# A change to a kernel

A Trainium2 kernel in raw Bass. Each change is traced through the code before it is run; then its result is given, and at the end why.

## The inputs

The reference program's inputs, by name, type and shape:

~~~text
x: float32 [4, 256, 256]
itok_BxS_13_99985: int32 [4, 256]
ctx_2048: float32 [4, 256, 256]
mask_1xSxS2_ff0: float32 [1, 256, 256]
L0_ffn_w1: float32 [1024, 256]
L0_ffn_w2: float32 [256, 1024]
L1_xattn_Wq: float32 [256, 2048]
L1_xattn_bq: float32 [2048]
L1_xattn_Wk: float32 [256, 512]
L1_xattn_bk: float32 [512]
L1_xattn_Wv: float32 [256, 512]
L1_xattn_bv: float32 [512]
L1_xattn_Wo: float32 [2048, 256]
L1_xattn_qn_w: float32 [128]
L1_xattn_kn_w: float32 [128]
L1_ffn_gate_w: float32 [256, 32]
L1_ffn_wg: float32 [32, 256, 96]
L1_ffn_wu: float32 [32, 256, 96]
L1_ffn_wd: float32 [32, 96, 256]
L1_ffn_sg: float32 [256, 192]
L1_ffn_su: float32 [256, 192]
L1_ffn_sd: float32 [192, 256]
~~~

## The kernel

This version passes the check below. Parts that the changes do not touch are left out, as marked.

~~~python
from contextlib import ExitStack
import concourse.bass as bass
from concourse import mybir
F32 = mybir.dt.float32
F32R = mybir.dt.float32r
BF16 = mybir.dt.bfloat16
I32 = mybir.dt.int32
ALU = mybir.AluOpType
ACT = mybir.ActivationFunctionType
AX = mybir.AxisListType
P = 128
MAGIC = 12582912.0
def build_program(nc, x, itok, ctx_in, mask_in, w1, w2, Wq, bq, Wk, bk, Wv, bv, Wo, qn_w, kn_w,
                  gate_w, wg, wu, wd, sg, su, sd, out):
    B, S, D = x.shape
    T = B * S
    NT = T // P
    ND = D // P
    NE0 = ctx_in.shape[0]
    SPAN = 12500 // NE0
    FF = w1.shape[0]
    NF = FF // P
# ... lines 23 to 26 left out
    NE, _, FE = wg.shape
    FS = sg.shape[1]
    TOPK = 6
    HALF = T // 2
    NHALF = 2
    LN_EPS, Q_EPS, RMS_EPS = 1e-5, 1e-5, 1e-6
    with ExitStack() as ctx:
# ... lines 34 to 38 left out
        x_sb = sb("x_sb", [P, NT, D])
        xn = sb("xn", [P, NT, D])
# ... lines 41 to 45 left out
        identb = sb("identb", [P, P], BF16)
        ones = sb("ones", [P, P])
        neg_half = sb("neg_half", [P, 2])
# ... lines 49 to 62 left out
        ps = ctx.enter_context(nc.psum_tensor("ps", [P, 8, 512], F32))
        psb = ps[:, :, :].rearrange("p a b -> p (a b)").bitcast(BF16).rearrange("p (a b) -> p a b", a=8)
# ... lines 65 to 75 left out
        k_ss = sb("k_ss", [P, 2])
# ... lines 77 to 89 left out
        sc = sb("sc", [P, 4, 2, S])
# ... lines 91 to 99 left out
        ctx_sb = sb("ctx_sb", [P, NT, D])
        itok_sb = sb("itok_sb", [P, T], I32)
        emask = sb("emask", [P, NE0, T], BF16)
        m_s = sb("m_s", [P, 2, HALF])
        m_t = sb("m_t", [P, 2, HALF])
        m_h = sb("m_h", [P, 3, HALF], F32R)
        m_l = sb("m_l", [P, 3, HALF], F32R)
        w1_sb = sb("w1_sb", [P, NF, D])
        w2_sb = sb("w2_sb", [P, ND, FF])
# ... lines 109 to 111 left out
        wirms = sb("wirms", [P, 2])
        w1_q = sb("w1_q", [P, NF, D], BF16)
        w2_q = sb("w2_q", [P, ND, FF], BF16)
        w1T = sb("w1T", [P, ND, FF], BF16)
        w2T = sb("w2T", [P, NF, D], BF16)
        amax = sb("amax", [P, NT])
# ... lines 118 to 127 stand in the diff
        h_q = m_s[:, :, :].rearrange("p a b -> p (a b)").bitcast(BF16).rearrange("p (a b) -> p a b", a=2)
        hT = m_t[:, :, :].rearrange("p a b -> p (a b)").bitcast(BF16).rearrange("p (a f t) -> p a f t", a=2, f=NF)
        hmax = sb("hmax", [P, NT])
        hrec = sb("hrec", [P, NT])
# ... lines 132 to 134 left out
        layer0.close()
        EG = 4
        GF = EG * FE
        JT = GF // P
# ... lines 139 to 145 stand in the diff
        comb = [[w[:, :, :].bitcast(F32).rearrange("p a b -> p (a b)") for w in ws]
                for ws in ((wq_h, wq_l, wo_h), (wo_l, wq_r, wo_r))]
        wg_r = sb("wg_r", [P, ND, GF])
        wu_r = sb("wu_r", [P, ND, GF])
        wd_r = sb("wd_r", [P, JT, D])
# ... lines 151 to 154 left out
        wd_h = sb("wd_h", [P, 2, JT, D], F32R)
        wd_l = sb("wd_l", [P, 2, JT, D], F32R)
        e_s = sb("e_s", [P, 2, HALF])
        e_h, e_l = (c[:, :, :].rearrange("p a b -> p (a b)")[:, 0:3 * HALF].rearrange("p (a b) -> p a b", a=3)
# ... lines 159 to 162 left out
        sd_r = sb("sd_r", [FSH, NS, D])
# ... lines 164 to 172 left out
        yT = xn[:, :, :].rearrange("p a b -> p (a b)").rearrange("p (d t) -> p d t", d=ND)
        load = {n: sem("ld_" + n) for n in ("x0", "x1", "ctx0", "ctx1", "itok", "w1", "w2", "small", "bkv", "knq", "mask", "gate",
# ... lines 175 to 179 left out
        stat_ready = sem("stat_ready")
# ... lines 181 to 184 left out
        xT_lo = sem("xT_lo")
        ctxT_ps = sem("ctxT_ps")
        ctxT_hi = sem("ctxT_hi")
        ctxT_lo = sem("ctxT_lo")
        emask_made = sem("emask_made")
# ... lines 190 to 195 left out
        down_done = sem("down_done")
# ... lines 197 to 201 left out
        wT_ps = sem("wT_ps")
        wT_ready = sem("wT_ready")
        xq_ready = sem("xq_ready")
# ... lines 205 to 276 left out
        act_scale_ready = sem("act_scale_ready")
        x_scale_ready = sem("x_scale_ready")
        x_rounded = sem("x_rounded")
        x_integers = sem("x_integers")
        h_scale_ready = sem("h_scale_ready")
        h_rounded = sem("h_rounded")
        w_round = sem("w_round")
        pool_waits = sem("pool_waits")
        act_waits = sem("act_waits")
        NPAIR = NT // 2
        XT_BANKS = ((0, 1, 2, 3), (0, 2, 3, 4), (1, 1, 1, 3))
        CTX_UNITS = NHALF * ND
        def three(pe, dst, wh, wl, vh, vl, start, stop, **kw):
# ... lines 290 to 295 stand in the diff
        FIRST = LAG_WO
        UPG = JT * NHALF
        UNITS = 2 * UPG
# ... lines 299 to 313 left out
        def _(sp):
            x_v = x.rearrange("b (t p) d -> p (b t) d", p=P)
            for n in range(NHALF):
                sp.dma_start(x_sb[:, n * NT // 2:(n + 1) * NT // 2, :],
                             x_v[:, n * NT // 2:(n + 1) * NT // 2, :]).then_inc(load[f"x{n}"], 16)
            ctx_v = ctx_in.rearrange("b (t p) d -> p (b t) d", p=P)
            for n in range(NHALF):
                sp.dma_start(ctx_sb[:, n * NT // 2:(n + 1) * NT // 2, :],
                             ctx_v[:, n * NT // 2:(n + 1) * NT // 2, :]).then_inc(load[f"ctx{n}"], 16)
            sp.dma_start(itok_sb[:, :], itok.rearrange("b s -> (b s)").unsqueeze(0).broadcast_to([P, T])).then_inc(load["itok"], 16)
            sp.dma_start(w1_sb[:, :, :], w1.rearrange("(t p) d -> p t d", p=P)).then_inc(load["w1"], 16)
            sp.dma_start(w2_sb[:, :, :], w2.rearrange("(t p) d -> p t d", p=P)).then_inc(load["w2"], 16)
# ... lines 326 to 375 left out
            with sp.Fori(1, NG // 2) as i:
                for slot in range(2):
                    sp.wait_ge(moe_split, 6 * (2 * i + slot))
                    load_experts(2 * i + slot)
                    sp.wait_ge(e_comb, NS * NHALF + (2 * i + slot - 1) * UPG)
                    load_combine(2 * i + slot, slot)
            out_v = out.rearrange("b (t p) d -> p (b t) d", p=P)
            for n in range(NT // 2):
                sp.wait_ge(out_ready, n + 1)
                sp.dma_start(out_v[:, 2 * n:2 * n + 2, :], x_sb[:, 2 * n:2 * n + 2, :]).then_inc(stored, 16)
# ... lines 386 to 407 left out
        def _(pool):
            step = [0]
            def link(ins):
                step[0] += 1
                ins.then_inc(pool_step, 1)
                pool.wait_ge(pool_step, step[0])
# ... lines 414 to 419 left out
            pool.tensor_copy(identb[:, :], ident[:, :])
            pool.memset(neg_magic[:, :], -MAGIC).then_inc(consts_made, 1)
            pool.wait_ge(consts_made, 1)
            def norm_scale(n, c):
                pool.wait_ge(stat_ready, n * NPAIR + c + 1)
                pool.tensor_tensor(rstd[:, 2 * c:2 * c + 2], veps[:, 2 * c:2 * c + 2], neg_half[:, 0:2],
                                   ALU.pow).then_inc(rstd_ready, 1)
# ... lines 427 to 431 left out
            def first_weights(n):
# ... lines 433 to 435 left out
                elif n == 1:
# ... lines 437 to 439 left out
                    pool.tensor_tensor(knq[:, :], knq[:, :], qnb, ALU.mult).then_inc(knq_made, 1)
                elif n < 2 + G:
# ... lines 442 to 446 left out
                elif n < 2 + G + len(WO_EARLY):
                    h = n - 2 - G
                    if h == 0:
                        pool.wait_ge(load["wo"], 16)
# ... lines 451 to 461 stand in the diff
                    pool.wait_ge(wme_ready, 1)
                    pool.tensor_tensor(wrms[:, :], wme[:, :], neg_half[:, 0:2], ALU.pow)
# ... lines 464 to 477 stand in the diff
                pool.wait_ge(h_scale_ready, t + 1)
                pool.tensor_scalar(h_slots[t % HS], h_slots[t % HS], hscl[:, t:t + 1], MAGIC, ALU.mult, ALU.add).then_inc(h_rounded, 1)
                pool.wait_ge(h_rounded, t + 1)
                if t >= 2:
                    pool.wait_ge(hT_ps, t - 1)
                pool.tensor_scalar(h_q[:, t % 2, :], h_slots[t % HS], 1.0, -MAGIC, ALU.mult, ALU.add).then_inc(h_integers, 1)
            norm_scale(2, 0)
# ... lines 485 to 488 left out
            def attention(i, k, last):
                def live(j):
                    return j >= 0 and not (last and j >= NSTEP)
                if last and added_batch(k - 2) is not None:
                    norm_scale(3, added_batch(k - 2))
                j = k - LAG_EXP
                if live(j):
                    wait_alone(pool, s_inv, NSTEP * i + j + 1, pool_waits)
                    for t in range(2):
                        pool.tensor_scalar(sc[:, j % 4, t, :], sc[:, j % 4, t, :], einv[:, j % 2, t:t + 1], 1.0,
                                           ALU.mult, ALU.mult).then_inc(s_normed, 1)
                j = k - LAG_Q
                if live(j):
                    pool.wait_ge(q_ve_ready, NSTEP * i + j + 1)
                    pool.tensor_tensor(q_rs[:, j % 2, :], q_ve[:, j % 2, :], neg_half[:, 0:2], ALU.pow).then_inc(q_rs_ready, 1)
                b = kv_batch(k - 2)
                if b is not None and not (last and b >= B):
                    pool.wait_ge(k_ve_ready, B * i + b + 1)
                    pool.tensor_tensor(k_rs[:, :], k_ve[:, :], neg_half[:, 0:2], ALU.pow).then_inc(k_rs_ready, 1)
                b = kv_batch(k - 3)
                if b is not None and not (last and b >= B):
# ... lines 510 to 570 left out
            def split_group(g, slot):
                wait_alone(pool, load["moe"], (g + 1) * 16 * (2 * ND + 1), pool_waits)
                wait_alone(pool, e_down, (g - 1) * UPG + NS * NHALF, pool_waits)
# ... lines 574 to 580 left out
        def _(pe):
            def norm_transposes(m, c):
                pe.wait_ge(xn_ready, m * NPAIR + c + 1)
                for d in range(ND):
                    for t in range(2):
                        last = pe.transpose(ps[:, XT_BANKS[m][c], (2 * d + t) * P:(2 * d + t + 1) * P],
                                            xn[:, 2 * c + t, d * P:(d + 1) * P], ident[:, :])
                last.then_inc(xT_ps, 1)
            def keep_warm(n, bank):
                for _ in range(n):
                    pe.matmul(ps[:, bank, :].rearrange("p (a b) -> p a b", b=P), identb[:, :],
                              identb[:, :].unsqueeze(1).broadcast_to([P, 512 // P, P]), start=True, stop=True)
            pe.wait_ge(consts_made, 1)
            keep_warm(14, 7)
            for n in range(NHALF):
                for c in range(2 * n, 2 * n + 2):
                    norm_transposes(0, c)
                pe.wait_ge(load[f"ctx{n}"], 16)
                for d in range(ND):
                    for t in range(NT // 2):
                        last = pe.transpose(ps[:, 4 + ND * n + d, t * P:(t + 1) * P],
# ... lines 602 to 611 stand in the diff
                    pe.wait_ge(wme_ready, 1)
                    pe.wait_ge(small_ready, 1)
                col = slice(e * D + f * P, e * D + (f + 1) * P)
                for d in range(ND):
                    last = three(pe, ps[:, u % 4, :], ctxT_h[:, d, col], ctxT_l[:, d, col],
                                 xT_h[:, d, n * HALF:(n + 1) * HALF], xT_l[:, d, n * HALF:(n + 1) * HALF],
# ... lines 618 to 627 stand in the diff
                                 m_h[:, u % 3, t * P:(t + 1) * P], m_l[:, u % 3, t * P:(t + 1) * P],
                                 ctxT_h[:, f, e * D:(e + 1) * D], ctxT_l[:, f, e * D:(e + 1) * D],
                                 e == 0 and f == 0 and tile % 2 == 0, e == NE0 - 1 and f == ND - 1,
                                 skip_group_check=True)
                last.then_inc(down_done, 1)
            for u in range(units + M_LAG):
                if u < units:
                    up(u)
                if u == WSS_UNIT:
                    pe.wait_ge(gated, WSS_UNIT - 2)
                    pe.wait_ge(wss_ready, 2)
                    pe.wait_ge(load["small"], 48)
                    pe.transpose(ps[:, WSS_BANK, P:P + NH + 2], smalls[:, :], ident[0:NH + 2, 0:NH + 2])
# ... lines 641 to 651 stand in the diff
                    for d in range(ND):
                        last = pe.transpose(psb[:, 2 + h, f * D + d * P:f * D + (d + 1) * P],
                                            w2_q[:, d, (h * NF // 2 + f) * P:(h * NF // 2 + f + 1) * P], identb[:, :])
# ... lines 655 to 660 stand in the diff
                                            xq[:, 2 * c + t, d * P:(d + 1) * P], identb[:, :])
                last.then_inc(xqT_ps, 1)
            def ffn_up(t):
# ... lines 664 to 669 stand in the diff
                                         w1T[:, d, h * 512:(h + 1) * 512], start=(d == 0), stop=(d == ND - 1))
                last.then_inc(h_ps, 1)
            def ffn_transpose(t):
                pe.wait_ge(hq_ready, t + 1)
                if t >= 2:
                    pe.wait_ge(hT_ready, t - 1)
                for f in range(NF):
                    last = pe.transpose(psb[:, 4 + t % 2, f * P:(f + 1) * P], h_q[:, t % 2, f * P:(f + 1) * P], identb[:, :])
                last.then_inc(hT_ps, 1)
            def ffn_down(t):
# ... lines 680 to 682 left out
                for f in range(NF):
                    last = pe.matmul(ps[:, 6 + t % 2, 0:D], hT[:, t % 2, f, :], w2T[:, f, :], start=(f == 0), stop=(f == NF - 1))
                last.then_inc(y_ps, 1)
            def attention(i, k, last_turn):
# ... lines 687 to 689 left out
                if 0 <= k < NPAIR:
                    pe.wait_ge(xT_lo, NPAIR + k + 1)
                if last_turn and k > NSTEP + LAG_Q:
                    if k == NSTEP + LAG_Q + 1:
                        pe.wait_ge(q_ve_ready, NSTEP * NKV)
                    keep_warm(4, 0)
# ... lines 696 to 770 left out
                if b is not None and not (last_turn and b >= B):
# ... lines 772 to 775 left out
                    tok = (b % B) * S
                    for t in range(2):
                        for d in range(ND):
                            last = three(pe, ps[:, 1, t * 2 * HD:(t + 1) * 2 * HD],
                                         ctxT_h[:, d, tok + t * P:tok + (t + 1) * P], ctxT_l[:, d, tok + t * P:tok + (t + 1) * P],
# ... lines 781 to 783 left out
                if last_turn and c is not None:
                    if c == 0:
                        pe.wait_ge(kT_lo, B * NKV)
                    else:
                        pe.wait_ge(xT_lo, 2 * NPAIR + c)
# ... lines 789 to 791 left out
            def gate(c):
                pe.wait_ge(xT_lo, 2 * NPAIR + c + 1)
                if c == 0:
                    pe.wait_ge(gw_split, 1)
                    pe.wait_ge(s_scaled, NSTEP * NKV - 1)
                for t in range(2 * c, 2 * c + 2):
                    for d in range(ND):
                        last = three(pe, ps[:, 2, t * NE:(t + 1) * NE], xT_h[:, d, t * P:(t + 1) * P],
                                     xT_l[:, d, t * P:(t + 1) * P], gw_h[:, d, :], gw_l[:, d, :], d == 0, d == ND - 1)
                last.then_inc(gate_ps, 1)
            pe.wait_ge(wT_ready, 4)
            keep_warm(12, 0)
            quantised_transposes(0)
            ffn_up(0)
            quantised_transposes(1)
            ffn_up(1)
            quantised_transposes(2)
            ffn_up(2)
# ... lines 810 to 826 left out
            def shared_up(u):
                f, n = u // NHALF, u % NHALF
                tok = slice(n * HALF, (n + 1) * HALF)
                if u == 0:
                    pe.wait_ge(xT_lo, 2 * NPAIR + 3)
# ... lines 832 to 835 left out
                for m, done in ((0, eg_ps), (1, eu_ps)):
                    for d in range(ND):
                        last = three(pe, ps[0:FSH, 2 * (u % 2) + m, :], sgu_h[:, m, d, f * FSH:(f + 1) * FSH],
                                     sgu_l[:, m, d, f * FSH:(f + 1) * FSH], xT_h[:, d, tok], xT_l[:, d, tok], d == 0, d == ND - 1)
# ... lines 840 to 865 left out
            def experts(i, k, last_turn):
                u0 = UNITS * i + SU
                if not (last_turn and k >= UNITS):
                    slot, f, n = k // UPG % 2, k % UPG // NHALF, k % NHALF
                    tok = slice(n * HALF, (n + 1) * HALF)
# ... lines 871 to 873 left out
                    for m, wh, wl, done in ((0, wg_h, wg_l, eg_ps), (1, wu_h, wu_l, eu_ps)):
                        for d in range(ND):
                            last = three(pe, ps[:, 2 * (k % 2) + m, :], wh[:, slot, d, f * P:(f + 1) * P],
                                         wl[:, slot, d, f * P:(f + 1) * P], xT_h[:, d, tok], xT_l[:, d, tok],
# ... lines 878 to 880 left out
                if j >= 0:
                    slot, f, n = j // UPG % 2, j % UPG // NHALF, j % NHALF
                    pe.wait_ge(e_lo, u0 + j + 1)
                    for d in range(ND):
                        last = three(pe, ps[:, 4 + ND * n + d, :], wd_h[:, slot, f, d * P:(d + 1) * P],
                                     wd_l[:, slot, f, d * P:(d + 1) * P], e_h[:, j % 3, :], e_l[:, j % 3, :],
                                     False, last_turn and j >= UNITS - NHALF, skip_group_check=True)
                    last.then_inc(e_down, 1)
            run_experts(pe, experts)
            for n in range(NT // 2):
                pe.wait_ge(yT_ready, ND * (n // 2 + 1))
                for t in range(2):
                    for d in range(ND):
                        last = pe.transpose(ps[:, n, t * D + d * P:t * D + (d + 1) * P],
# ... lines 895 to 897 left out
        def _(act):
            act.wait_ge(consts_made, 1)
            act.activation(k_ss[:, :], neg_half[:, :], ACT.Silu)
            def norm_high(m, c):
                act.wait_ge(xT_ps, m * NPAIR + c + 1)
                act.activation(xT_h[:, :, 2 * c * P:2 * (c + 1) * P],
                               ps[:, XT_BANKS[m][c], :].rearrange("p (d t) -> p d t", d=ND), ACT.Copy).then_inc(xT_hi, 1)
            for n in range(NHALF):
                for c in range(2 * n, 2 * n + 2):
                    norm_high(0, c)
# ... lines 908 to 914 stand in the diff
                    act.wait_ge(down_done, u - 2)
                act.activation(m_h[:, u % 3, :], m_t[:, u % 2, :], ACT.Copy).then_inc(m_hi, 1)
            for u in range(units):
# ... lines 918 to 921 left out
                if u == 1:
                    act.wait_ge(load["w1"], 16)
                    act.activation(w1_q[:, :, :], w1_sb[:, :, :], ACT.Square, accum_out=wss[:, 0:1]).then_inc(wss_ready, 1)
                if u == 3:
                    act.wait_ge(load["w2"], 16)
                    act.activation(w2_q[:, :, :], w2_sb[:, :, :], ACT.Square, accum_out=wss[:, 1:2]).then_inc(wss_ready, 1)
                if u == WSS_UNIT:
                    act.wait_ge(wme_ready, 1)
                    act.activation(bqT[:, :], ps[:, WSS_BANK, P:P + NH], ACT.Copy).then_inc(small_ready, 1)
# ... lines 931 to 942 stand in the diff
                act.wait_ge(x_rounded, c + 1)
                act.activation(xq[:, 2 * c:2 * c + 2, :], xn[:, 2 * c:2 * c + 2, :], ACT.Identity,
                               bias=neg_magic[:, 0:1]).then_inc(x_integers, 1)
            def quantised_copy(c):
                act.wait_ge(xqT_ps, c + 1)
                act.activation(xqT[:, :, 2 * c * P:2 * (c + 1) * P],
                               psb[:, 4 + c, 0:2 * ND * P].rearrange("p (d t) -> p d t", d=ND), ACT.Copy).then_inc(xqT_ready, 1)
            def hidden(t):
                act.wait_ge(h_ps, t + 1)
                if t % 2 == 0:
                    act.wait_ge(act_scale_ready, t // 2 + 1)
                if t >= HS:
                    act.wait_ge(h_integers, t - HS + 1)
                act.activation(h_slots[t % HS], ps[:, 2 * (t % 2):2 * (t % 2) + 2, :].rearrange("p a b -> p (a b)"),
                               ACT.Gelu, scale=adeq[:, t:t + 1]).then_inc(h_ready, 1)
            def hT_copy(t):
# ... lines 959 to 961 left out
                act.activation(hT[:, t % 2, :, :].rearrange("p a b -> p (a b)"), psb[:, 4 + t % 2, :], ACT.Copy).then_inc(hT_ready, 1)
            def attention(i, k, last_turn):
# ... lines 964 to 977 left out
                if live(j):
                    act.wait_ge(s_max, g + j + 1)
                    for t in range(2):
                        last = act.activation(sc[:, j % 4, t, :], sc[:, j % 4, t, :], ACT.Exp, bias=nmax[:, j % 2, t:t + 1],
# ... lines 982 to 984 left out
                if b is not None and not (last_turn and b >= B):
                    act.wait_ge(kT_ps, B * i + b + 1)
                    act.activation(kT_h[:, b % B, :], ps[:, 1, 0:S], ACT.Copy).then_inc(kT_hi, 1)
                b = kv_batch(k - 2)
                if b is not None and not (last_turn and b >= B):
                    act.wait_ge(kv_biased, B * i + b + 1)
                    for t in range(2):
                        last = act.activation(k_sq[:, t, :], kv_sb[:, t, 0:HD], ACT.Square, accum_out=k_ss[:, t:t + 1])
                    last.then_inc(k_squared, 1)
                j = k - LAG_T
                if live(j):
# ... lines 996 to 998 left out
                    act.activation(pT_h[:, j % 2, :, :].rearrange("p a b -> p (a b)"), ps[:, 4 + j % 2, :], ACT.Copy).then_inc(pT_hi, 1)
                j = k - LAG_PV
                if live(j):
                    act.wait_ge(o_ps, g + j + 1)
                    act.activation(oT_h[:, j % 2, :], ps[:, 6, 0:S], ACT.Copy).then_inc(o_hi, 1)
                b = kv_batch(k - 2)
                if b is not None and not (last_turn and b >= B):
                    act.activation(v_h[:, b % B, :, :], kv_sb[:, :, HD:2 * HD], ACT.Copy).then_inc(v_hi, 1)
                if last_turn and added_batch(k - 3) is not None:
                    norm_high(2, added_batch(k - 3))
                if k == KV_SPLIT - 1 and not last_turn:
# ... lines 1010 to 1021 stand in the diff
                hT_copy(t)
                if t == NT - 3:
                    attention(0, 2 - KV_LEAD, False)
# ... lines 1025 to 1031 left out
            SU = NS * NHALF
            for u in range(SU + 1):
# ... lines 1034 to 1038 left out
                if u >= 1:
# ... lines 1040 to 1043 left out
                    act.activation(e_h[0:FSH, j % 3, :], e_s[0:FSH, j % 2, :], ACT.Copy).then_inc(e_hi, 1)
                if u == SU - 2:
                    act.wait_ge(cT_ps, 1)
                    act.activation(cT[:, :], ps[0:NE, 6:8, :].rearrange("p a b -> p (a b)"), ACT.Copy).then_inc(cT_ready, 1)
            def experts(i, k, last_turn):
                u0 = UNITS * i + SU
                j = k - 1
                if j >= 0 and not (last_turn and j >= UNITS):
                    act.wait_ge(e_comb, u0 + j + 1)
                    act.wait_ge(e_down, u0 + j - 2)
                    act.activation(e_h[:, j % 3, :], e_s[:, j % 2, :], ACT.Copy).then_inc(e_hi, 1)
# ... lines 1055 to 1059 left out
            for n in range(NHALF):
                act.wait_ge(e_down, NG * UPG + SU - 1 + n)
                for d in range(ND):
                    act.activation(yT[:, d, n * HALF:(n + 1) * HALF], ps[:, 4 + ND * n + d, :], ACT.Copy).then_inc(yT_ready, 1)
        @block.vector
        def _(dve):
            step = [0]
            def mark(ins):
                step[0] += 1
                ins.then_inc(dve_step, 1)
                return step[0]
            def after(n):
                dve.wait_ge(dve_step, n)
            def link(ins):
                after(mark(ins))
            def stats(t):
                return dve.bn_stats(stat6[:, t, :], x_sb[:, t, :])
            def mean_variance(t):
                return dve.bn_aggr(mv[:, t, :], stat6[:, t, :])
            def variance_eps(c):
                dve.tensor_scalar(veps[:, 2 * c:2 * c + 2], mv[:, 2 * c:2 * c + 2, 1], LN_EPS, None, ALU.add).then_inc(stat_ready, 1)
            def pair_stats(c):
                stats(2 * c)
                link(stats(2 * c + 1))
                mean_variance(2 * c)
                link(mean_variance(2 * c + 1))
                variance_eps(c)
            def norm(n, c):
                dve.wait_ge(rstd_ready, n * NPAIR + c + 1)
                for t in range(2 * c, 2 * c + 2):
                    last = dve.tensor_scalar(xn[:, t, :], x_sb[:, t, :], mv[:, t, 0:1], rstd[:, t:t + 1],
                                             ALU.subtract, ALU.mult)
                return last
# ... lines 1093 to 1095 left out
            def norm_low(m, c):
                dve.wait_ge(xT_hi, m * NPAIR + c + 1)
                tok = slice(2 * c * P, 2 * (c + 1) * P)
                dve.tensor_tensor(xT_l[:, :, tok], ps[:, XT_BANKS[m][c], :].rearrange("p (d t) -> p d t", d=ND),
                                  xT_h[:, :, tok].bitcast(F32), ALU.subtract).then_inc(xT_lo, 1)
            for c in range(NPAIR):
                if c % 2 == 0:
                    dve.wait_ge(load[f"x{c // 2}"], 16)
# ... lines 1104 to 1119 stand in the diff
                n, d = c // ND, c % ND
                tok = slice(n * HALF, (n + 1) * HALF)
                dve.wait_ge(ctxT_hi, c + 1)
                dve.tensor_tensor(ctxT_l[:, d, tok], ps[:, 4 + c, :], ctxT_h[:, d, tok].bitcast(F32),
                                  ALU.subtract).then_inc(ctxT_lo, 1)
            for c in range(2):
                norm_low(0, c)
            for c in range(ND):
                ctx_low(c)
# ... lines 1129 to 1135 stand in the diff
            w2qf = w2_q[:, :, :].rearrange("p a b -> p (a b)")
            def quantise_weights(n):
                m, op, h = n // 6, n // 2 % 3, n % 2
                w, q = ((w1f, w1qf), (w2f, w2qf))[m]
                c = slice(h * FF, (h + 1) * FF)
                if n == 0:
                    dve.wait_ge(wrms_ready, 1)
                if n >= 2:
                    dve.wait_ge(w_round, n - 1)
                if op == 0:
                    last = dve.tensor_scalar(w[:, c], w[:, c], wrms[:, m:m + 1], 1.0, ALU.mult, ALU.min)
                elif op == 1:
                    last = dve.tensor_scalar(w[:, c], w[:, c], -1.0, MAGIC, ALU.max, ALU.add)
# ... lines 1149 to 1155 stand in the diff
                    dve.wait_ge(m_lo, u - 1)
                dve.tensor_tensor(m_t[:, u % 2, :], m_s[:, u % 2, :], ps[:, u % 4, :], ALU.mult).then_inc(gated, 1)
            def low_unit(u):
# ... lines 1159 to 1164 stand in the diff
                if u == WSS_UNIT:
                    dve.wait_ge(wss_ps, 1)
# ... lines 1167 to 1217 stand in the diff
                    return j >= 0 and not (last_turn and j >= NSTEP)
                if last_turn and added_batch(k - 4) is not None:
                    norm_low(2, added_batch(k - 4))
                j = k - LAG_MAX
                if live(j):
# ... lines 1223 to 1226 left out
                    for t in range(2):
                        last = dve.scalar_tensor_tensor(out=sc[:, j % 4, t, :], in0=ps[:, 2 + j % 2, t * S:(t + 1) * S],
                                                        scalar=q_rs[:, j % 2, t:t + 1], in1=mask_sb[:, t, :],
                                                        op0=ALU.mult, op1=ALU.add)
                    last.then_inc(s_scaled, 1)
                j = k - LAG_Q
                if live(j):
                    head = G * i + j % G + G * (j // NSTEP)
                    dve.wait_ge(q_squared, g + j + 1)
                    dve.scalar_tensor_tensor(out=q_l[:, j % 2, :], in0=ps[:, 0, 0:S], scalar=bqT[:, bass.ds(head, 1)],
                                             in1=q_h[:, j % 2, :].bitcast(F32), op0=ALU.add, op1=ALU.subtract).then_inc(q_lo, 1)
                j = k - LAG_MAX
                if live(j):
                    dve.wait_ge(s_scaled, g + j + 1)
                    dve.tensor_reduce(nmax[:, j % 2, :], sc[:, j % 4, :, :], AX.X, ALU.max, negate=True).then_inc(s_max, 1)
                j = k - LAG_EXP
                if live(j):
                    dve.wait_ge(s_exp, g + j + 1)
                    dve.reciprocal(einv[:, j % 2, :], esum[:, j % 2, :]).then_inc(s_inv, 1)
                j = k - LAG_Q
                if live(j):
                    dve.wait_ge(q_ss, g + j + 1)
                    dve.tensor_scalar(q_ve[:, j % 2, :], ps[:, 0, S:S + 2], HD * RMS_EPS, None, ALU.add).then_inc(q_ve_ready, 1)
# ... lines 1250 to 1265 left out
                if b is not None and not (last_turn and b >= B):
                    dve.wait_ge(k_squared, B * i + b + 1)
                    dve.tensor_scalar(k_ve[:, :], k_ss[:, :], 1.0 / HD, RMS_EPS, ALU.mult, ALU.add).then_inc(k_ve_ready, 1)
# ... lines 1269 to 1289 left out
                if live(j) and j % G == G - 1:
# ... lines 1291 to 1293 left out
                    dve.tensor_tensor(xb, xb, ps[:, 7, :], ALU.add).then_inc(y_added, 1)
                if last_turn and added_batch(k - 1) is not None:
                    last_added(added_batch(k - 1))
                if last_turn and added_batch(k - 2) is not None:
                    norm(3, added_batch(k - 2)).then_inc(xn_ready, 1)
            for t in range(NT + 5):
# ... lines 1300 to 1303 left out
                if t < NT:
                    one = slice(t, t + 1)
                    dve.wait_ge(h_ready, t + 1)
                    largest = mark(dve.tensor_reduce(hmax[:, one], h_slots[t % HS], AX.X, ALU.max, apply_absolute_value=True))
                if t < NT:
                    after(largest)
                    unit = mark(dve.tensor_scalar(hmax[:, one], hmax[:, one], Q_EPS, 1.0 / 127.0, ALU.max, ALU.mult))
                j = t - 5
                if 0 <= j < NT:
                    dve.wait_ge(x2_ready, j + 1)
                    summed = mark(stats(j))
                if t < NT:
                    after(unit)
                    dve.reciprocal(hscl[:, one], hmax[:, one]).then_inc(h_scale_ready, 1)
                    dve.tensor_scalar(hdeq[:, one], hmax[:, one], wirms[:, 1:2], None, ALU.mult)
                j = t - 4
                if 0 <= j < NT:
                    dve.wait_ge(y_ps, j + 1)
                    dve.scalar_tensor_tensor(out=x_sb[:, j, :], in0=ps[:, 6 + j % 2, 0:D], scalar=hdeq[:, j:j + 1],
                                             in1=x_sb[:, j, :], op0=ALU.mult, op1=ALU.add).then_inc(x2_ready, 1)
                j = t - 5
                if 0 <= j < NT:
                    after(summed)
                    aggregated = mark(mean_variance(j))
# ... lines 1328 to 1330 left out
                if t in (NT, NT + 1):
                    norm(2, t - NT).then_inc(xn_ready, 1)
# ... lines 1333 to 1344 left out
            norm(2, 2).then_inc(xn_ready, 1)
            norm(2, 3).then_inc(xn_ready, 1)
# ... lines 1347 to 1350 left out
            norm(3, NPAIR - 1).then_inc(xn_ready, 1)
            norm_low(2, NPAIR - 1)
            dve.memset(gs[:, :, NE:NE + 2], -1.0)
            def combine_weights(n):
# ... lines 1355 to 1361 left out
                else:
# ... lines 1363 to 1368 left out
                    dve.tensor_tensor(gc[:, :, :], gc[:, :, :], grec[:, :].unsqueeze(2).broadcast_to([P, NT, NE]),
                                      ALU.mult).then_inc(c_ready, 1)
            SU = NS * NHALF
            for u in range(SU + 1):
# ... lines 1373 to 1377 left out
                if u < SU:
                    dve.wait_ge(e_silu, u + 1)
                    dve.wait_ge(eu_ps, u + 1)
                    dve.tensor_tensor(e_s[0:FSH, u % 2, :], e_s[0:FSH, u % 2, :], ps[0:FSH, 2 * (u % 2) + 1, :],
                                      ALU.mult).then_inc(e_comb, 1)
                if u < 2:
                    combine_weights(u)
            def experts(i, k, last_turn):
# ... lines 1386 to 1390 left out
                if not (last_turn and k >= UNITS):
                    dve.wait_ge(e_silu, u0 + k + 1)
                    dve.wait_ge(eu_ps, u0 + k + 1)
                    dve.tensor_tensor(e_s[:, k % 2, :], e_s[:, k % 2, :], ps[:, 2 * (k % 2) + 1, :], ALU.mult).then_inc(e_mult, 1)
# ... lines 1395 to 1398 left out
                    dve.tensor_tensor(e_s[:, k % 2, :], e_s[:, k % 2, :], comb[slot][f][:, n * HALF:(n + 1) * HALF],
                                      ALU.mult).then_inc(e_comb, 1)
            run_experts(dve, experts)
            for n in range(NT // 2):
                dve.wait_ge(yb_ps, n + 1)
                xb = x_sb[:, 2 * n:2 * n + 2, :].rearrange("p a b -> p (a b)")
                dve.tensor_tensor(xb, xb, ps[:, n, :], ALU.add).then_inc(out_ready, 1)
# ... lines 1406 to 1426 left out
~~~

## The check

Each version is built for the chip and then run in the instruction-level simulator with its race detector on. The run must end, and the outputs must be finite and agree with the reference within bounds. A version can fail by a data race, a semaphore race, a deadlock, NaN or inf, wrong values, a read of memory that it has not written, or a refusal by the build. The simulator fills memory that was never written with NaN and refuses most reads of bytes that still belong to an earlier tile. The race detector takes semaphore waits and drains, with what follows from them, as order. Queue order serves between TensorE's matmuls and transposes, except in the row-tile case below; on another engine it does not order a compute instruction's write after an earlier compute instruction's read, whatever the distance. It also counts as data races, when nothing orders them, two engines on one PSUM bank and 32-partition quadrant, reads included; two matmuls from different row tiles of one tiling mode into one bank and quadrant; and two Pool instructions in which different Q7 cores both read or both write the same 16 partitions, the cores being counted from each operand's start partition. A wait on an engine's compute instruction covers its earlier compute instructions. Most reads of SBUF or PSUM bytes last written under another tensor's name are refused, padding included.

## Change 1, to the kernel above

~~~diff
--- before.py
+++ after.py
@@ -118,10 +118,10 @@
         arec = sb("arec", [P, NT])
         ascl = sb("ascl", [P, NT])
         adeq = sb("adeq", [P, NT])
-        xq = w1_q
+        xq = ctx_sb[:, :, :].rearrange("p a b -> p (a b)").bitcast(BF16)[:, 0:NT * D].rearrange("p (a b) -> p a b", a=NT)
         xqT = sc[:, 0:2, :, :].rearrange("p a b c -> p (a b c)").bitcast(BF16).rearrange("p (d t) -> p d t", d=ND)
         h_slots = [m[:, :, :].rearrange("p a b -> p (a b)").rearrange("p (a b) -> p a b", a=2)[:, half, :]
-                   for m in (ctx_sb, w1_sb, w2_sb) for half in range(2)]
+                   for m in (w1_sb, w2_sb, ctx_sb) for half in range(2)]
         HS = len(h_slots)
         H_LAG = 2
         H_LEAD = 4
@@ -139,7 +139,7 @@
         NG = NE // EG
         M_LAG = 3
         WSS_BANK = 2
-        WEIGHT_UNITS = (4, 6, 7, 9, 11, 12, 14)
+        WEIGHT_UNITS = (4, 6, 7, 8, 9, 10, 11)
         WSS_UNIT = 5
         cT = sb("cT", [NE, T])
         c_dram = nc.dram_tensor("combine_weights", [NE, T], F32, kind="Internal").ap()
@@ -290,6 +290,11 @@
             pe.matmul(dst, wh, vh, start=start, stop=False, **kw)
             pe.matmul(dst, wh, vl, start=False, stop=False, **kw)
             return pe.matmul(dst, wl, vh, start=False, stop=stop, **kw)
+        L0_UNITS = NHALF * NE0 * ND
+        W1T_UNIT = L0_UNITS - 1
+        RESIDUAL_UNIT = L0_UNITS - 4
+        def unit0(u):
+            return u // (NE0 * ND), u // ND % NE0, u % ND
         block = ctx.enter_context(nc.Block())
         LAG_Q, LAG_S, LAG_MAX, LAG_EXP, LAG_T, LAG_PV, LAG_WO = 1, 2, 3, 4, 5, 6, 7
         NSTEP = B * G
@@ -451,11 +456,16 @@
                     split(wo_h[:, h, :], wo_l[:, h, :], wo_r[:, h, :], wo_split)
             for c in range(NPAIR):
                 norm_scale(0, c)
-            for u in range(NE0 * ND * NHALF):
-                e, n = u // (ND * NHALF), u % NHALF
+            def round_inputs(c):
+                pool.wait_ge(x_scale_ready, c + 1)
+                for t in range(2 * c, 2 * c + 2):
+                    last = pool.tensor_scalar(xn[:, t, :], xn[:, t, :], ascl[:, t:t + 1], MAGIC, ALU.mult, ALU.add)
+                last.then_inc(x_rounded, 1)
+            for u in range(L0_UNITS):
+                n, e, f = unit0(u)
                 pool.wait_ge(gated, u + 1)
-                if u % (ND * NHALF) == 0:
-                    pool.wait_ge(emask_made, e + 1)
+                if f == 0:
+                    pool.wait_ge(emask_made, n * NE0 + e + 1)
                 pool.tensor_tensor(m_t[:, u % 2, :], m_t[:, u % 2, :], emask[:, e, n * HALF:(n + 1) * HALF],
                                    ALU.mult).then_inc(masked, 1)
                 if u == WSS_UNIT:
@@ -464,14 +474,14 @@
                     pool.tensor_tensor(wirms[:, :], wme[:, :], pos_half[:, :], ALU.pow).then_inc(wrms_ready, 1)
                 if u in WEIGHT_UNITS:
                     first_weights(WEIGHT_UNITS.index(u))
-            for c in range(NPAIR + 1):
-                if c < NPAIR:
-                    norm_scale(1, c)
-                if c >= 1:
-                    pool.wait_ge(x_scale_ready, c)
-                    for t in range(2 * c - 2, 2 * c):
-                        last = pool.tensor_scalar(xn[:, t, :], xn[:, t, :], ascl[:, t:t + 1], MAGIC, ALU.mult, ALU.add)
-                    last.then_inc(x_rounded, 1)
+                if u in (RESIDUAL_UNIT, RESIDUAL_UNIT + 1):
+                    norm_scale(1, u - RESIDUAL_UNIT)
+            round_inputs(0)
+            round_inputs(1)
+            norm_scale(1, 2)
+            norm_scale(1, 3)
+            round_inputs(2)
+            round_inputs(3)
             for n in range(len(WEIGHT_UNITS), 2 + G + len(WO_EARLY)):
                 first_weights(n)
             for t in range(NT):
@@ -602,10 +612,14 @@
                                             ctx_sb[:, n * NT // 2 + t, d * P:(d + 1) * P], ident[:, :])
                     last.then_inc(ctxT_ps, 1)
             pe.wait_ge(ctxT_lo, ND)
-            pe.wait_ge(xT_lo, NPAIR)
-            units = NE0 * ND * NHALF
+            pe.wait_ge(xT_lo, 2)
+            units = L0_UNITS
             def up(u):
-                e, f, n = u // (ND * NHALF), u // NHALF % ND, u % NHALF
+                n, e, f = unit0(u)
+                if u == 2:
+                    pe.wait_ge(xT_lo, NPAIR)
+                if u == NE0 // NHALF * ND:
+                    pe.wait_ge(ctxT_lo, CTX_UNITS)
                 if u >= 4:
                     pe.wait_ge(gated, u - 3)
                 if u == WSS_UNIT + 1:
@@ -618,10 +632,8 @@
                                  d == 0, d == ND - 1)
                 last.then_inc(up_done, 1)
             def down(u):
-                e, f, n = u // (ND * NHALF), u // NHALF % ND, u % NHALF
+                n, e, f = unit0(u)
                 pe.wait_ge(m_lo, u + 1)
-                if u == 1:
-                    pe.wait_ge(ctxT_lo, CTX_UNITS)
                 for t in range(NT // 2):
                     tile = n * NT // 2 + t
                     last = three(pe, ps[:, 4 + tile // 2, tile % 2 * D:(tile % 2 + 1) * D],
@@ -641,11 +653,13 @@
                     pe.matmul(ps[:, WSS_BANK, 0:2], ones[:, :], wss[:, :], start=True, stop=True).then_inc(wss_ps, 1)
                 if u >= M_LAG:
                     down(u - M_LAG)
-            pe.wait_ge(w_round, 6)
-            for d in range(ND):
-                for f in range(NF):
-                    last = pe.transpose(psb[:, d, f * P:(f + 1) * P], w1_q[:, f, d * P:(d + 1) * P], identb[:, :])
-                last.then_inc(wT_ps, 1)
+                if W1T_UNIT <= u < W1T_UNIT + ND:
+                    d = u - W1T_UNIT
+                    pe.wait_ge(w_round, 6)
+                    pe.wait_ge(stat_ready, NPAIR + d + 1)
+                    for f in range(NF):
+                        last = pe.transpose(psb[:, 4 + d, f * P:(f + 1) * P], w1_q[:, f, d * P:(d + 1) * P], identb[:, :])
+                    last.then_inc(wT_ps, 1)
             pe.wait_ge(w_round, 12)
             for h in range(2):
                 for f in range(NF // 2):
@@ -655,6 +669,8 @@
                 last.then_inc(wT_ps, 1)
             def quantised_transposes(c):
                 pe.wait_ge(xq_ready, c + 1)
+                if c < ND:
+                    pe.wait_ge(wT_ready, c + 1)
                 for d in range(ND):
                     for t in range(2):
                         last = pe.transpose(psb[:, 4 + c, (2 * d + t) * P:(2 * d + t + 1) * P],
@@ -664,6 +680,7 @@
                 pe.wait_ge(xqT_ready, t // 2 + 1)
                 if t >= 2:
                     pe.wait_ge(h_ready, t - 1)
+                pe.wait_ge(wT_ready, ND if t == 0 else ND + 2)
                 for h in range(2):
                     for d in range(ND):
                         last = pe.matmul(ps[:, 2 * (t % 2) + h, :], xqT[:, d, t * P:(t + 1) * P],
@@ -908,7 +925,10 @@
                 for d in range(ND):
                     act.wait_ge(ctxT_ps, ND * n + d + 1)
                     act.activation(ctxT_h[:, d, n * HALF:(n + 1) * HALF], ps[:, 4 + ND * n + d, :], ACT.Copy).then_inc(ctxT_hi, 1)
-            units = NE0 * ND * NHALF
+            units = L0_UNITS
+            def w1T_copy(d):
+                act.wait_ge(wT_ps, d + 1)
+                act.activation(w1T[:, d, :], psb[:, 4 + d, :], ACT.Copy).then_inc(wT_ready, 1)
             def m_high(u):
                 act.wait_ge(masked, u + 1)
                 if u >= 3:
@@ -931,12 +951,10 @@
                 if u >= 1:
                     m_high(u - 1)
             m_high(units - 1)
-            act.activation(k_ss[:, :], neg_half[:, :], ACT.Gelu)
-            for c in range(2):
-                act.wait_ge(wT_ps, c + 1)
-                act.activation(w1T[:, c, :], psb[:, c, :], ACT.Copy).then_inc(wT_ready, 1)
-            for c in range(2):
-                act.wait_ge(wT_ps, c + 3)
+            for d in range(ND):
+                w1T_copy(d)
+            def w2T_copy(c):
+                act.wait_ge(wT_ps, ND + c + 1)
                 act.activation(w2T[:, c * NF // 2:(c + 1) * NF // 2, :].rearrange("p a b -> p (a b)"),
                                psb[:, 2 + c, :], ACT.Copy).then_inc(wT_ready, 1)
             def quantised(c):
@@ -1010,12 +1028,21 @@
                     act.wait_ge(load["wkv"], 32 * i + 64)
                     act.wait_ge(kv_ps, B * i + B)
                     act.activation(wkv_h[:, :, :], wkv_r[:, :, :], ACT.Copy).then_inc(kv_hi, 1)
-            for c in range(NPAIR):
-                quantised(c)
-                quantised_copy(c)
-                if c >= 1:
-                    hidden(c - 1)
-            hidden(NPAIR - 1)
+            quantised(0)
+            quantised(1)
+            act.activation(k_ss[:, :], neg_half[:, :], ACT.Gelu)
+            quantised_copy(0)
+            quantised_copy(1)
+            hidden(0)
+            w2T_copy(0)
+            w2T_copy(1)
+            quantised(2)
+            hidden(1)
+            quantised_copy(2)
+            quantised(3)
+            hidden(2)
+            quantised_copy(3)
+            hidden(3)
             for t in range(NT):
                 if t + H_LEAD < NT:
                     hidden(t + H_LEAD)
@@ -1104,16 +1131,19 @@
                 pair_stats(c)
             for c in range(NPAIR):
                 norm(0, c).then_inc(xn_ready, 1)
-            def expert_mask(e):
+            def expert_mask(m):
+                n, e = m // NE0, m % NE0
+                tok = slice(n * HALF, (n + 1) * HALF)
+                if m == 0:
+                    dve.wait_ge(load["itok"], 16)
                 if e == 0:
-                    dve.wait_ge(load["itok"], 16)
-                    ins = dve.tensor_scalar(emask[:, e, :], itok_sb[:, :], float(SPAN), None, ALU.is_lt)
+                    ins = dve.tensor_scalar(emask[:, e, tok], itok_sb[:, tok], float(SPAN), None, ALU.is_lt)
                 elif e == NE0 - 1:
-                    ins = dve.tensor_scalar(emask[:, e, :], itok_sb[:, :], float(SPAN * e), None, ALU.is_ge)
+                    ins = dve.tensor_scalar(emask[:, e, tok], itok_sb[:, tok], float(SPAN * e), None, ALU.is_ge)
                 else:
-                    dve.wait_ge(emask_made, e)
-                    link(dve.tensor_scalar(above, itok_sb[:, :], float(SPAN * (e + 1)), None, ALU.is_ge))
-                    ins = dve.scalar_tensor_tensor(out=emask[:, e, :], in0=itok_sb[:, :], scalar=float(SPAN * e),
+                    dve.wait_ge(emask_made, m)
+                    link(dve.tensor_scalar(above, itok_sb[:, tok], float(SPAN * (e + 1)), None, ALU.is_ge))
+                    ins = dve.scalar_tensor_tensor(out=emask[:, e, tok], in0=itok_sb[:, tok], scalar=float(SPAN * e),
                                                    in1=above, op0=ALU.is_ge, op1=ALU.subtract)
                 ins.then_inc(emask_made, 1)
             def ctx_low(c):
@@ -1129,7 +1159,7 @@
             for c in range(2, NPAIR):
                 norm_low(0, c)
             expert_mask(0)
-            above = sc[:, 2:4, :, :].rearrange("p a b c -> p (a b c)")
+            above = sc[:, 2, :, :].rearrange("p b c -> p (b c)")
             w1f = w1_sb[:, :, :].rearrange("p a b -> p (a b)")
             w2f = w2_sb[:, :, :].rearrange("p a b -> p (a b)")
             w1qf = w1_q[:, :, :].rearrange("p a b -> p (a b)")
@@ -1149,7 +1179,7 @@
                 else:
                     last = dve.tensor_scalar(q[:, c], w[:, c], -MAGIC, None, ALU.add)
                 last.then_inc(w_round, 1)
-            units = NE0 * ND * NHALF
+            units = L0_UNITS
             def gate_unit(u):
                 dve.wait_ge(silu_done, u + 1)
                 if u >= 2:
@@ -1159,6 +1189,42 @@
                 dve.wait_ge(m_hi, u + 1)
                 dve.tensor_tensor(m_l[:, u % 3, :], m_t[:, u % 2, :], m_h[:, u % 3, :].bitcast(F32),
                                   ALU.subtract).then_inc(m_lo, 1)
+            def pair_steps(a, b, c):
+                if a is not None:
+                    pair = x_sb[:, 2 * a:2 * a + 2, :].rearrange("p a b -> p (a b)")
+                    dve.wait_ge(down_done, (a // 2 + 1) * units // NHALF)
+                    added = mark(dve.tensor_tensor(pair, pair, ps[:, 4 + a, :], ALU.add))
+                if b is not None:
+                    p = slice(2 * b, 2 * b + 2)
+                    normed = mark(norm(1, b))
+                if a is not None:
+                    after(added)
+                    stats(2 * a)
+                    summed = mark(stats(2 * a + 1))
+                if b is not None:
+                    after(normed)
+                    largest = mark(dve.tensor_reduce(amax[:, p], xn[:, p, :], AX.X, ALU.max, apply_absolute_value=True))
+                if a is not None:
+                    after(summed)
+                    mean_variance(2 * a)
+                    aggregated = mark(mean_variance(2 * a + 1))
+                if b is not None:
+                    after(largest)
+                    unit = mark(dve.tensor_scalar(amax[:, p], amax[:, p], Q_EPS, 1.0 / 127.0, ALU.max, ALU.mult))
+                if a is not None:
+                    after(aggregated)
+                    variance_eps(a)
+                if b is not None:
+                    after(unit)
+                    dve.reciprocal(ascl[:, p], amax[:, p]).then_inc(x_scale_ready, 1)
+                    dve.tensor_scalar(adeq[:, p], amax[:, p], wirms[:, 0:1], None, ALU.mult).then_inc(act_scale_ready, 1)
+                if c is not None:
+                    dve.wait_ge(x_integers, c + 1)
+                    p = slice(2 * c, 2 * c + 2)
+                    dve.tensor_scalar(xq[:, p, :], xq[:, p, :], -128.0, 127.0, ALU.max, ALU.min).then_inc(xq_ready, 1)
+            EXPERT_MASKS = {0: (1,), 2: (2, 3), 3: (4, 5), 4: (6, 7)}
+            HALF0_STEPS = ((0, None, None), (1, None, None), (None, 0, None), (None, 1, None))
+            HALF1_STEPS = ((2, None, 0), (3, None, 1), (None, 2, None), (None, 3, 2), (None, None, 3))
             quantised = 0
             for u in range(units):
                 gate_unit(u)
@@ -1167,51 +1233,20 @@
                     dve.tensor_scalar(wme[:, :], ps[:, WSS_BANK, 0:2], 1.0 / (FF * D), Q_EPS, ALU.mult, ALU.max).then_inc(wme_ready, 1)
                 if u >= 1:
                     low_unit(u - 1)
-                if u == 0:
+                for m in EXPERT_MASKS.get(u, ()):
+                    expert_mask(m)
+                if u == 1:
                     for c in range(ND, CTX_UNITS):
                         ctx_low(c)
-                elif u in (2, 5, 8):
-                    expert_mask(u // 3 + 1)
-                elif u > WSS_UNIT:
-                    quantise_weights(quantised)
-                    quantised += 1
-                    if u >= units - 3:
+                elif WSS_UNIT < u < RESIDUAL_UNIT:
+                    for _ in range(12 // (RESIDUAL_UNIT - WSS_UNIT - 1)):
                         quantise_weights(quantised)
                         quantised += 1
+                elif u >= RESIDUAL_UNIT:
+                    pair_steps(*HALF0_STEPS[u - RESIDUAL_UNIT])
             low_unit(units - 1)
-            for c in range(NPAIR + 2):
-                if c < NPAIR:
-                    pair = x_sb[:, 2 * c:2 * c + 2, :].rearrange("p a b -> p (a b)")
-                    dve.wait_ge(down_done, units - 1 + c // 2)
-                    added = mark(dve.tensor_tensor(pair, pair, ps[:, 4 + c, :], ALU.add))
-                if 1 <= c <= NPAIR:
-                    p = slice(2 * c - 2, 2 * c)
-                    normed = mark(norm(1, c - 1))
-                if c < NPAIR:
-                    after(added)
-                    stats(2 * c)
-                    summed = mark(stats(2 * c + 1))
-                if 1 <= c <= NPAIR:
-                    after(normed)
-                    largest = mark(dve.tensor_reduce(amax[:, p], xn[:, p, :], AX.X, ALU.max, apply_absolute_value=True))
-                if c < NPAIR:
-                    after(summed)
-                    mean_variance(2 * c)
-                    aggregated = mark(mean_variance(2 * c + 1))
-                if 1 <= c <= NPAIR:
-                    after(largest)
-                    unit = mark(dve.tensor_scalar(amax[:, p], amax[:, p], Q_EPS, 1.0 / 127.0, ALU.max, ALU.mult))
-                if c < NPAIR:
-                    after(aggregated)
-                    variance_eps(c)
-                if 1 <= c <= NPAIR:
-                    after(unit)
-                    dve.reciprocal(ascl[:, p], amax[:, p]).then_inc(x_scale_ready, 1)
-                    dve.tensor_scalar(adeq[:, p], amax[:, p], wirms[:, 0:1], None, ALU.mult).then_inc(act_scale_ready, 1)
-                if c >= 2:
-                    dve.wait_ge(x_integers, c - 1)
-                    p = slice(2 * c - 4, 2 * c - 2)
-                    dve.tensor_scalar(xq[:, p, :], xq[:, p, :], -128.0, 127.0, ALU.max, ALU.min).then_inc(xq_ready, 1)
+            for steps in HALF1_STEPS:
+                pair_steps(*steps)
             def attention(i, k, last_turn):
                 g = NSTEP * i
                 def live(j):
~~~

### Trace

1. Hunks, in the diff's order.
   - Buffers: `xq` moves from `w1_q` to the first half of `ctx_sb`; `h_slots` becomes w1, w2, ctx.
   - `WEIGHT_UNITS` becomes 4, 6–11.
   - New `L0_UNITS`, `W1T_UNIT`, `RESIDUAL_UNIT`, `unit0`: the unit order is now half, expert, f.
   - Pool: emask waits by half; `norm_scale(1, ...)` moves into the unit loop; `round_inputs` is added.
   - PE `up`/`down`: new indices and waits on `xT_lo` and `ctxT_lo`.
   - PE w1 transposes move into the unit loop at u = 15, 16, banks 4 and 5.
   - `quantised_transposes` and `ffn_up` gain waits on `wT_ready`.
   - ACT: `w1T_copy` reads banks 4, 5; `w2T_copy` becomes a function, called later; the Gelu warm-up and the `quantised`/`hidden` order change.
   - DVE: eight half masks, a smaller `above`, `pair_steps` in place of the tail loop, a new place for weight quantisation.

2. Sizes. `EXPERT_MASKS` plus mask 0 gives masks 0–7, so NE0 = 4. Banks of 512 F32 and the transposes give D = 256, ND = 2, T = 1024, HALF = 512, NT = 8, NPAIR = 4, FF = 1024, NF = 8. `L0_UNITS` = 16, `W1T_UNIT` = 15, `RESIDUAL_UNIT` = 12. Quantisation runs at u = 6..11, with `12 // 6` = 2 calls each, which makes 12. That matches `w_round` 12.

3. Are the first `up` units covered? Units 0 and 1 use tokens 0–511 (pairs 0, 1) and banks 0, 1, and `pe.wait_ge(xT_lo, 2)` covers both. Unit 2 (bank 2) waits for NPAIR. Unit 4 is e = 2, whose columns start at 512, and it waits `ctxT_lo` for CTX_UNITS = 4. DVE gives increments 3 and 4 at u = 1, after `low_unit(0)`, which needs only unit 0 masked and copied. PE reaches `down(0)` at u = 3 with `m_lo` 1, so no cycle forms there.

4. Does `down` hit a busy bank? Units 0–7 write banks 4, 5, read earlier by `ctx_low(0..1)` and covered by `ctxT_lo >= ND`. Units 8–15 write banks 6, 7, covered by the wait at unit 4. The start flag falls at e = 0, f = 0 on even tiles, once per bank. The Trainium skill's PSUM page says such a start clears the whole bank's written bits on the quadrants written; the odd tile then overwrites on clear bits.

5. Masks. Pool at u = 2 waits `emask_made` 2, made by DVE at u = 0. At u = 4 and 6 it waits 3 and 4, made at DVE u = 2. At u = 8 and 10 it waits 5 and 6, made at u = 3; u = 12 and 14 need 7 and 8, made at u = 4. `above` is `sc[:, 2]`, 2 × S = 512 elements, equal to `tok`. Its rewrite waits `emask_made, m`, so the previous reader has finished.

6. Residual in the loop. At DVE u = 12, `pair_steps(0, None, None)` waits `down_done` 8. PE's `down(7)` runs at u = 10 and needs `m_lo` 8, given at DVE u = 8. Bank 4 is then final while PE writes 6 and 7. `variance_eps(0)` raises `stat_ready` to 5, and Pool's `norm_scale(1, 0)` at u = 12 takes it after `masked` 13. DVE u = 14 runs `norm(1, 0)` on `rstd_ready` 5. These waits all look backwards.

7. Do the w1 transposes collide with residual reads? At u = 15 PE waits `w_round` 6 and `stat_ready` 5 before writing bank 4; at u = 16 it waits `stat_ready` 6 before bank 5. `variance_eps` follows the bank read through `after(added)`, so both banks have been read.

8. Does `xq` in `ctx_sb` collide with `h_slots`? `xq` takes NT × D × 2 = 4096 bytes, exactly slot 4. `hidden(4)` on ACT follows `quantised_copy(3)`, which waits `xqT_ps` 4, so all PE reads of `xq` are over. `hidden(0)` overwrites `w1_sb`: ACT has waited `wT_ps` 1, behind PE's `w_round` 6. `hidden(2)` overwrites `w2_sb` after `w2T_copy`, behind `w_round` 12. The order of the bytes is sound.

9. Where do the w2 copies stand relative to PE? After its unit loop PE waits `w_round` 12, transposes w2 into banks 2 and 3, and raises `wT_ps` to 4. Bank reads are over, since `down(15)` waited `m_lo` 16. The following PE definitions issue nothing until the printed lines
   `pe.wait_ge(wT_ready, 4)`, `keep_warm(12, 0)`, `quantised_transposes(0)`, `ffn_up(0)`.
   Is that wait removed by the diff? The hunk at old line 664 ends at an offset of +17 (664,6 to 680,7), and the next hunk is 908 to 925, also +17. Nothing between is changed, and these lines lie just before old line 810. The wait for 4 remains.

10. Who raises `wT_ready`? `w1T_copy(0)` and `w1T_copy(1)` give 2. The two `w2T_copy` calls give 3 and 4. The new ACT order is
    `quantised(0)`, `quantised(1)`, Gelu, `quantised_copy(0)`, `quantised_copy(1)`, `hidden(0)`, `w2T_copy(0)`, `w2T_copy(1)`.
    `quantised_copy(0)` begins with `act.wait_ge(xqT_ps, 1)`. `xqT_ps` is raised by `last.then_inc(xqT_ps, 1)` at the end of PE's `quantised_transposes(0)`, which stands behind `pe.wait_ge(wT_ready, 4)`.

11. Values at the stop. ACT passes `w1T_copy(0)`, `w1T_copy(1)` (`wT_ready` = 2), then `quantised(0)` and `quantised(1)` after Pool's `round_inputs(0)` and `round_inputs(1)`. It then waits `xqT_ps` >= 1 with the value 0. PE waits `wT_ready` >= 4 with the value 2. Each engine's instruction stream takes its waits in program order, so neither passes. In the version before, both `w2T` copies preceded the first `quantised_copy`, so the wait for 4 was met. The printed lines show no other incrementer of either semaphore, and `quantised_copy` and `quantised_transposes` are the natural sole owners of `xqT_ps`.

12. Could the new waits make the old one harmless? `quantised_transposes(c)` asks `wT_ready` c + 1, and `ffn_up(0)` asks ND = 2; later ones ask 4. They fit the new ACT order by themselves, but the wait for 4 still comes before all of them.

13. The rest. DVE's `HALF1_STEPS` first step needs `x_integers` 1, which ACT gives before it stops, so DVE can go on: Pool's `norm_scale(1, 2)` follows `round_inputs(1)`, and step (None, 2, None) finds its `rstd`. The last two steps wait `x_integers` 3 and 4, given by `quantised(2)` and `quantised(3)`, which lie behind the stuck ACT wait. DVE and Pool then stall too.

14. Weighing. No race or bad value was found in the layer-0 part. The cycle between PE at `wT_ready` 4 and ACT at `xqT_ps` 1 does not depend on timing and exists on every schedule. The forecast is that the run stops there in a deadlock.

Verdict before the run: it deadlocks (chance of passing: 3 in 100).

### Result

The version deadlocked.

~~~text
DeadlockException: Deadlock detected!
simulate(): machine quiescent with 48 timeline(s) still parked — deadlock:
  core 0 I-1346: parked on SemWait { wait: SyncWait { sync_type: semaphore, id: 146, ant_name: Some("wT_ready"), wait_mode: sem_ge_imm, wait_value: Some(4), wait_reg: None }, receive_overhead_ns: 29 }
  core 0 I-383: parked on SemWait { wait: SyncWait { sync_type: semaphore, id: 224, ant_name: Some("h_scale_ready"), wait_mode: sem_ge_imm, wait_value: Some(1), wait_reg: None }, receive_overhead_ns: 35 }
~~~

## Trying a fix

Steps 9 to 11 found this. I-1346 is PE's kept `wait_ge(wT_ready, 4)`, stuck at 2; I-383 is Pool's `h_scale_ready` 1, stalled downstream. Two of 48 parked entries are shown. The repair can admit `quantised_transposes(0)` after ND copies; `ffn_up(1)` already asks ND + 2.

~~~diff
--- before.py
+++ after.py
@@ -817,5 +817,5 @@
                                      xT_l[:, d, t * P:(t + 1) * P], gw_h[:, d, :], gw_l[:, d, :], d == 0, d == ND - 1)
                 last.then_inc(gate_ps, 1)
-            pe.wait_ge(wT_ready, 4)
+            pe.wait_ge(wT_ready, ND)
             keep_warm(12, 0)
             quantised_transposes(0)
~~~

The two `w1T_copy` calls supply ND without `xqT_ps`, so the cycle opens. Banks 0 and 1 are free after `m_lo` 16; `ffn_up(1)` waits for both w2 copies before writing banks 2 and 3. The printed order through `hidden(3)` then closes no cycle. The remaining risk is a left-out load that relies on the old `h_slots` order or on `xq` lying in `w1_q`. Passing is likely. Chance of passing: 85 in 100.

The patched version passed the check.

The run confirms that the program ends within bounds; the patched version was not run on a chip. The patch cures the fault and keeps the whole change. The ND wait holds back only `keep_warm(12, 0)`: `quantised_transposes(0)` already waits for `xq_ready` 1, which follows `quantised(0)` and so both `w1T_copy` calls. The forecast's risk about loads was a guess at left-out lines. Its claim about the order through `hidden(3)` also rested on left-out lines: PE's calls of `quantised_transposes(3)` and `ffn_up(3)` are not printed, and PE's lines 810 to 826 are left out. The single hunk was tested alone.

## Why change 1 failed

Each engine takes its waits in program order, so a wait must not stand ahead of work that its own increments need. The rule comes from the code. Before the change, both w2 copies preceded the first `quantised_copy`, and that order protected the same wait.

A chip would hang too (not run): the Trainium skill's page on debugging hangs names unsatisfiable semaphore waits as a cause.

The trace in hindsight. The trace's forecast was right, and steps 9 to 11 decided it. Step 11's "natural sole owners" for `xqT_ps` was a guess about left-out lines; the runs agree with it. Step 12 foresaw that the new waits fit the new order by themselves. The patched version relies on them for the w2 copies: `ffn_up(1)` is the first to ask for ND + 2. No second fault showed. Two statements of the trace were too wide, without effect on the forecast. In step 12, the wait for `c + 1` exists only for `c < ND`, so `quantised_transposes(2)` has no wait of its own on `wT_ready`. In step 1, `norm_scale(1, ...)` moves into the unit loop only for pairs 0 and 1; pairs 2 and 3 stay behind the loop.

To carry over. When a change moves increments of a semaphore later on one engine, check every wait on that semaphore, the unchanged ones too: list the increments that the wait needs, and see whether any of them now depends on work behind that wait. If one does, the wait must be removed, lowered or moved behind that work, or the increment must be moved ahead again. A coarse wait whose increments do not depend on work behind it may stay.
